# A change to a kernel

A Trainium2 kernel in raw Bass. Each change is traced through the code before it is run; then its result is given, and at the end why.

## The inputs

From the reference program:

~~~python
kernel_name = 'mk_cond_seq_d1_seqx_r8_de44b3'
~~~

The reference program's inputs, by name, type and shape:

~~~text
x: float32 [8, 128, 256]
pos_BxS: int32 [8, 128]
cond_2048: float32 [8, 256]
L0_cond_ln1_w: float32 [256]
L0_cond_ln1_tw: float32 [256, 256]
L0_cond_ln2_w: float32 [256]
L0_cond_ln2_tw: float32 [256, 256]
L0_cond_Wq: float32 [256, 256]
L0_cond_Wk: float32 [32, 256]
L0_cond_Wv: float32 [32, 256]
L0_cond_Wo: float32 [256, 256]
L0_cond_Wg: float32 [1024, 256]
L0_cond_Wu: float32 [1024, 256]
L0_cond_Wd: float32 [256, 1024]
~~~

## The kernel

This version passes the check below. Parts that the changes do not touch are left out, as marked.

~~~python
from contextlib import ExitStack
import numpy as np
import concourse.bass as bass
from concourse import mybir
F32 = mybir.dt.float32
F32R = mybir.dt.float32r
I32 = mybir.dt.int32
ALU = mybir.AluOpType
ACT = mybir.ActivationFunctionType
AX = mybir.AxisListType
P = 128
B, S, D = 8, 128, 256
HEADS, HD = 8, 32
INTER = 1024
EPS = 1e-6
ROPE_BASE = 10000.0
T = B * S
KT = D // P
QKV = HEADS * HD + 2 * HD
NR = HEADS + 1
HALF = HD // 2
PAIRS = B // 2
HT = T // 2
HB = B // 2
IT = INTER // P
WIDE = 512
SCALE = float(np.float32(1.0) / np.sqrt(np.float32(HD)))
TWO_PI = 2.0 * np.pi
def _cut(x, bits):
    e = np.floor(np.log2(x)) - (bits - 1)
    return float(np.floor(x / 2.0 ** e) * 2.0 ** e)
# ... lines 32 to 34 left out
ROUND = 1.5 * 2.0 ** 23
COARSE = 256.0
PI_LOW = float(np.nextafter(np.float32(np.pi), np.float32(0)))
C_COND, C_LN1, C_LN2, C_FREQ = 0, KT * B, KT * B + KT, KT * B + 2 * KT
C_SMALL = C_FREQ + HALF
C_IDENT, C_MASK, C_SEL = 0, P, P + HEADS
C_CONST = C_SEL + 2 * P
CHUNKS = 1 + 3 * (IT // 2)
W_RING = 6
WARM_UPS = (9, 7, 2)
STACK = 3
KD = STACK * HD
QK_RING = 4
TAB_STEPS = 13
ACT_WEIGHTS = (2, 1, 1, 0, 0, 1, 0, 2)
POOL_WEIGHTS = (1, 1, 1, 0, 0, 0, 0, 1)
SIN_TABLE = "trig_and_small"
MROWS = 2 * 2 * HEADS
assert KD + MROWS == P
def block_program(nc, smalls, pos, x_t, tw1, tw2, wqkv, weights, consts, out_t):
    with ExitStack() as ctx:
        def sb(name, shape, dt=F32):
            return ctx.enter_context(nc.sbuf_tensor(name, shape, dt))
        def sem(name):
            return ctx.enter_context(nc.semaphore(name))
# ... lines 60 to 67 left out
        w_h = sb("w_h", [P, CHUNKS, WIDE], F32R)
        w_l = sb("w_l", [P, CHUNKS, WIDE], F32R)
        ones = sb("ones", [P, P])
        eps = sb("eps", [P, 1])
        gain1 = sb("gain1", [P, KT, B])
        gain2 = sb("gain2", [P, KT, B])
        norm = sb("norm", [P, KT, HT])
        norm_h = sb("norm_h", [P, KT, T], F32R)
        norm_l = sb("norm_l", [P, KT, T], F32R)
        square = sb("square", [P, KT, HT])
        angle = sb("angle", [P, B, HALF])
        turns = sb("turns", [P, B, HALF])
        wrap = sb("wrap", [P, 2, B, HALF])
        trig = sb("trig", [P, 3, B, HALF])
        rms_ln = sb("rms_ln", [P, B])
        rstd1 = sb("rstd1", [P, B])
        by_cos = sb("by_cos", [P, NR, HD])
        by_sin = sb("by_sin", [P, NR, HD])
        turned = sb("turned", [P, 2, NR, HD])
        parts = sb("parts", [P, 2, NR, STACK, HD], F32R)
# ... lines 88 to 104 left out
        def bank(name):
            return ctx.enter_context(nc.psum_tensor(name, [P, WIDE], F32))
        a_ring = [bank(f"a_ring{i}") for i in range(2)]
        v_ring = [bank(f"v_ring{i}") for i in range(2)]
        s_ring = [bank(f"s_ring{i}") for i in range(2)]
        qkv_bank = bank("qkv_bank")
        pv_bank = bank("pv_bank")
        ld_small, ld_pos, ld_tw1, ld_tw2 = sem("ld_small"), sem("ld_pos"), sem("ld_tw1"), sem("ld_tw2")
        ld_x = [sem(f"ld_x{i}") for i in range(PAIRS)]
        ld_wqkv, ld_const = sem("ld_wqkv"), sem("ld_const")
        ld_w = [sem(f"ld_w{i}") for i in range(W_RING)]
        ones_ready, eps_ready, sel_ready = sem("ones_ready"), sem("eps_ready"), sem("sel_ready")
        scale1_done, scale2_done, gain1_ready, gain2_ready = sem("scale1_done"), sem("scale2_done"), sem("gain1_ready"), sem("gain2_ready")
        tab_step = sem("tab_step")
        trig_ready, table_ready = sem("trig_ready"), sem("table_ready")
        sq_ready, ss_done, ln1_ready, rstd1_ready = sem("sq_ready"), sem("ss_done"), sem("ln1_ready"), sem("rstd1_ready")
        xg_ready, xh_ready, xl_ready = sem("xg_ready"), sem("xh_ready"), sem("xl_ready")
        xg_late_ready, xl_late_ready = sem("xg_late_ready"), sem("xl_late_ready")
        wqkvh_ready, wqkvl_ready = sem("wqkvh_ready"), sem("wqkvl_ready")
        wh_ready, wl_ready = sem("wh_ready"), sem("wl_ready")
        qkv_done, qkv_read = sem("qkv_done"), sem("qkv_read")
        rope_step = sem("rope_step")
        turned_ready, hi_ready, lo_ready = sem("turned_ready"), sem("hi_ready"), sem("lo_ready")
        lo0_ready = sem("lo0_ready")
        a_full, a_free = sem("a_full"), sem("a_free")
        v_full, v_free = sem("v_full"), sem("v_free")
        top_hi, top_ready, rows_ready, top_t_ready = sem("top_hi"), sem("top_ready"), sem("rows_ready"), sem("top_t_ready")
        s_full, s_free = sem("s_full"), sem("s_free")
        pv_done, sumln_ready, suminv_ready, ctxn_ready, ctxh_ready, ctxl_ready = (
            sem("pv_done"), sem("sumln_ready"), sem("suminv_ready"), sem("ctxn_ready"), sem("ctxh_ready"), sem("ctxl_ready"))
        wo1_done, x2_ready = sem("wo1_done"), sem("x2_ready")
        sq2_ready, xg2_ready, rstd2_ready = sem("sq2_ready"), sem("xg2_ready"), sem("rstd2_ready")
        h2_ready, h2h_ready, h2l_ready = sem("h2_ready"), sem("h2h_ready"), sem("h2l_ready")
        acth_ready, actl_ready = sem("acth_ready"), sem("actl_ready")
        down_done = sem("down_done")
        down0_done = sem("down0_done")
        y_ready, stored = sem("y_ready"), sem("stored")
        ident = const[:, C_IDENT:C_IDENT + P]
        def toks(b, n=1):
            return slice(b * S, (b + n) * S)
        def half(h):
            return slice(h * HT, (h + 1) * HT)
        def gate_chunk(i):
            return 1 + 3 * (i // 2)
        def qkv_of(b):
            return {1: s_ring[1], 2: s_ring[0]}.get(b, qkv_bank)
        def pv_of(b):
            return qkv_bank if b >= B - 3 and b % 2 else pv_bank
        A_ORDER, V_ORDER = [], []
# ... lines 154 to 166 left out
        A_AT = {k: n for n, k in enumerate(A_ORDER)}
        V_AT = {k: n for n, k in enumerate(V_ORDER)}
# ... lines 169 to 171 left out
        def _(sp):
# ... lines 173 to 186 left out
            for n, (m, cols) in enumerate(y_parts):
                sp.wait_ge(y_ready, n + 1)
                sp.dma_start(od[:, m, cols], x[:, m, cols]).then_inc(stored, 16)
            sp.wait_ge(stored, 16 * len(y_parts))
        @block.tensor
        def _(pe):
            def a_slot(key):
                n = A_AT[key]
                if n >= 2:
                    pe.wait_ge(a_free, n - 1)
                return a_ring[n % 2]
            def v_slot(key):
                n = V_AT[key]
                if n >= 2:
                    pe.wait_ge(v_free, n - 1)
                return v_ring[n % 2]
            def three_pass(dst, pairs, first=True, last=True):
                terms = [t for wh, wl, xh, xl in pairs for t in ((wh, xh), (wh, xl), (wl, xh))]
                for n, (w, d) in enumerate(terms):
                    mm = pe.matmul(dst, w, d, start=first and n == 0, stop=last and n == len(terms) - 1)
                return mm
            def scales(tw, ld, dst, done):
                pe.wait_ge(ld, 16)
                for m in range(KT):
                    for k in range(KT):
                        mm = pe.matmul(dst[:, m * B:(m + 1) * B], tw[:, k, m * P:(m + 1) * P],
                                       small[:, C_COND + k * B:C_COND + (k + 1) * B], start=k == 0, stop=k == KT - 1)
                mm.then_inc(done, 1)
# ... lines 215 to 229 left out
            def turn_key(b):
                pe.wait_ge(hi_ready, 2 * (b + 1))
                if b == 0:
                    pe.wait_ge(lo0_ready, 2)
                else:
                    pe.wait_ge(lo_ready, 2 * b)
                dst = a_slot(("k", b))
                pe.transpose(dst[0:KD, 0:S], parts[:, b % 2, HEADS, :, :].rearrange("p a d -> p (a d)").bitcast(F32),
                             ident).then_inc(a_full, 1)
            def turn_queries(b, g):
                dst = a_slot(("q", b, g))
                for j in range(4):
                    mm = pe.transpose(dst[0:KD, j * S:(j + 1) * S],
                                      parts[:, b % 2, 4 * g + j, :, :].rearrange("p a d -> p (a d)").bitcast(F32), ident)
                mm.then_inc(a_full, 1)
            def scores(b, g):
                pe.wait_ge(a_free, A_AT[("q", b, g)] + 1)
                dst = v_slot(("s1", b, g))
                for j in range(4):
                    mm = pe.matmul(dst[:, j * S:(j + 1) * S], q_t[0:KD, b % QK_RING, 4 * g + j, :], k_t[0:KD, b % QK_RING, :],
                                   start=True, stop=True)
                mm.then_inc(v_full, 1)
            def turn_top(p):
                pe.wait_ge(top_ready, p + 1)
                dst = a_slot(("top", p))
                pe.matmul(dst[KD:P, 0:S], top_parts[:, p % 2, :, :, :].rearrange("p a b h -> p (a b h)").bitcast(F32),
                          ident, start=True, stop=True, tile_position=(0, KD)).then_inc(a_full, 1)
            def scores_t(b, g):
                pe.wait_ge(rows_ready, 2 * b + g + 1)
                n = 2 * b + g
                if n >= 2:
                    pe.wait_ge(s_free, n - 1)
                elif n == 0:
                    pe.wait_ge(qkv_read, 3)
                dst = s_ring[n % 2][:, :]
                heads = slice(4 * g, 4 * g + 4)
                pe.matmul(dst, k_t[:, b % QK_RING, :], q_t[:, b % QK_RING, heads, :].rearrange("p h t -> p (h t)"),
                          start=True, stop=True).then_inc(s_full, 1)
            def values(b):
                pe.wait_ge(s_free, 2 * b + 2)
                if b == B - 3:
                    pe.wait_ge(qkv_read, B)
                elif b >= 1:
                    pe.wait_ge(ctxn_ready, b if b < B - 3 else b - 1)
                for n, w in enumerate((v[:, b, :], ones[:, 0:HD])):
                    for t in range(KT):
                        for j in range(4):
                            at = n * KT * S + t * S
                            mm = pe.matmul(pv_of(b)[HD * j:HD * (j + 1), at:at + S], w, prob[:, b % 2, 4 * t + j, :],
                                           start=True, stop=True, tile_position=(0, HD * j))
                mm.then_inc(pv_done, 1)
            def out_project(h, m):
                pe.wait_ge(wl_ready, 1)
                pe.wait_ge(ctxh_ready, HB * (h + 1))
                pe.wait_ge(ctxl_ready, HB * (h + 1))
                dst = pv_of(B - 2 + m) if h else v_slot(("wo", h, m))
                cols = [slice(k * D + m * P, k * D + (m + 1) * P) for k in range(KT)]
                three_pass(dst[:, :], [(w_h[:, 0, cols[k]], w_l[:, 0, cols[k]], ctx_h[:, k, half(h)], ctx_l[:, k, half(h)])
                                       for k in range(KT)]).then_inc(wo1_done if h else v_full, 1)
            def sum_squares(h):
                dst = a_slot(("ss", h))
                for k in range(KT):
                    pe.wait_ge(sq2_ready, KT * h + k + 1)
                    mm = pe.matmul(dst[:, :], ones[:, :], square[:, k, :], start=k == 0, stop=k == KT - 1)
                mm.then_inc(a_full, 1)
            def gate_up(h, i):
                if i == 0:
                    pe.wait_ge(h2h_ready, KT * (h + 1))
                    pe.wait_ge(h2l_ready, KT * (h + 1))
                pe.wait_ge(wl_ready, gate_chunk(i) + 2)
                for slot, key, n, full in ((a_slot, "g", gate_chunk(i), a_full), (v_slot, "u", gate_chunk(i) + 1, v_full)):
                    dst = slot((key, h, i))
                    cols = [slice(k * 2 * P + i % 2 * P, k * 2 * P + i % 2 * P + P) for k in range(KT)]
                    three_pass(dst[:, :], [(w_h[:, n, cols[k]], w_l[:, n, cols[k]], norm_h[:, k, half(h)], norm_l[:, k, half(h)])
                                           for k in range(KT)]).then_inc(full, 1)
            def down(h, i):
                n = h * IT + i
                chunk = gate_chunk(i) + 2
                pe.wait_ge(wl_ready, chunk + 1)
                pe.wait_ge(actl_ready, n + 1)
                if i == 0 and h == 0:
                    pe.wait_ge(s_free, 2 * B)
                if i == 0 and h == 1:
                    pe.wait_ge(y_ready, KT)
                for m in range(KT):
                    r = slice(i % 2 * D + m * P, i % 2 * D + (m + 1) * P)
                    mm = three_pass(s_ring[m][:, :], [(w_h[:, chunk, r], w_l[:, chunk, r], act_h[:, n % 3, :], act_l[:, n % 3, :])],
                                    first=i == 0, last=i == IT - 1)
                    if m == 0 and i == IT - 1:
                        mm.then_inc(down0_done, 1)
                mm.then_inc(down_done, 1)
            def warm_up(n):
                for _ in range(n):
                    pe.matmul(s_ring[0][:, 0:P], ones[:, :], ones[:, :], start=True, stop=True)
            def first_squares(p):
                pe.wait_ge(sq_ready, p + 1)
                for b in range(2):
                    for k in range(KT):
                        mm = pe.matmul(pv_bank[:, 2 * p + b:2 * p + b + 1], square[:, k, toks(2 * (p % 2) + b)], ones[:, 0:1],
                                       start=k == 0, stop=k == KT - 1)
                mm.then_inc(ss_done, 1)
            pe.wait_ge(ones_ready, 1)
            warm_up(WARM_UPS[0])
            pe.wait_ge(ld_small, 16)
# ... lines 334 to 371 left out
                    values(s - 3)
                if s < B - 2:
                    scores(s, 1)
            turn_top(PAIRS - 1)
            out_project(0, 0)
            scores_t(B - 3, 0)
            out_project(0, 1)
            scores_t(B - 3, 1)
            scores_t(B - 2, 0)
            scores_t(B - 2, 1)
            sum_squares(0)
            values(B - 3)
            values(B - 2)
            scores_t(B - 1, 0)
            scores_t(B - 1, 1)
            gate_up(0, 0)
            values(B - 1)
            gate_up(0, 1)
            out_project(1, 0)
            out_project(1, 1)
            for h in range(2):
                for i in range(IT):
                    if h == 1 or i >= 2:
                        gate_up(h, i)
                    if i >= 2:
                        down(h, i - 2)
                    if h == 0 and i == 4:
                        sum_squares(1)
                down(h, IT - 2)
                down(h, IT - 1)
        @block.scalar
        def _(act_e):
            act_e.dma_start(pos_i[:, :], pos).then_inc(ld_pos, 16)
            def copy(dst, src):
                return nc.scalar.activation(dst, src, ACT.Copy)
            def cut_x(p):
                if p < 2:
                    act_e.wait_ge(xg_ready, p + 1)
                else:
                    act_e.wait_ge(xg_late_ready, p - 1)
                copy(norm_h[:, :, toks(2 * p, 2)], norm[:, :, toks(2 * (p % 2), 2)]).then_inc(xh_ready, 1)
            def square_x(p):
                act_e.wait_ge(ld_x[p], 16)
                if p >= 2:
                    act_e.wait_ge(ss_done, p - 1)
                nc.scalar.activation(square[:, :, toks(2 * (p % 2), 2)], x[:, :, toks(2 * p, 2)], ACT.Square).then_inc(sq_ready, 1)
            def cut_weight(n):
                act_e.wait_ge(ld_w[n % W_RING], 16 * (n // W_RING + 1))
                copy(w_h[:, n, :], w_s[:, n % W_RING, :]).then_inc(wh_ready, 1)
            def take(key):
                n = A_AT[key]
                act_e.wait_ge(a_full, n + 1)
                return a_ring[n % 2]
            def take_key(b):
                if b >= QK_RING:
                    act_e.wait_ge(s_full, 2 * (b - QK_RING) + 2)
                src = take(("k", b))
                copy(k_t[0:KD, b % QK_RING, :], src[0:KD, 0:S]).then_inc(a_free, 1)
            def take_queries(b, g):
                src = take(("q", b, g))
                copy(q_t[0:KD, b % QK_RING, 4 * g:4 * g + 4, :],
                     src[0:KD, :].rearrange("p (h t) -> p h t", h=4)).then_inc(a_free, 1)
            def take_top(p):
                src = take(("top", p))
                if p >= 2:
                    act_e.wait_ge(rows_ready, 4 * (p - 1))
                copy(top_t[KD:P, p % 2, :], src[KD:P, 0:S]).then_inc(a_free, 1)
            def exps(b, g):
                if b >= 2 and g == 0:
                    act_e.wait_ge(pv_done, b - 1)
                n = 2 * b + g
                act_e.wait_ge(s_full, n + 1)
                nc.scalar.activation(prob[:, b % 2, 4 * g:4 * g + 4, :], s_ring[n % 2][:, :].rearrange("p (h t) -> p h t", h=4),
                                     ACT.Exp, scale=SCALE).then_inc(s_free, 1)
            def invert_sums(b):
                act_e.wait_ge(pv_done, b + 1)
                if b >= 1:
                    act_e.wait_ge(suminv_ready, b)
                nc.scalar.activation(sum_ln[:, :], pv_of(b)[:, KT * S:2 * KT * S], ACT.Ln).then_inc(sumln_ready, 1)
                act_e.wait_ge(sumln_ready, b + 1)
                if b >= 2:
                    act_e.wait_ge(ctxn_ready, b - 1)
                nc.scalar.activation(sum_inv[:, b % 2, :], sum_ln[:, :], ACT.Exp, scale=-1.0).then_inc(suminv_ready, 1)
            def cut_ctx(b):
                act_e.wait_ge(ctxn_ready, b + 1)
                copy(ctx_h[:, :, toks(b)], ctx_n[:, b % 2, :, :]).then_inc(ctxh_ready, 1)
            def square_x2(h, m):
                if h:
                    act_e.wait_ge(a_full, A_AT[("ss", 0)] + 1)
                    act_e.wait_ge(x2_ready, m + 1)
                else:
                    act_e.wait_ge(ss_done, PAIRS)
                    act_e.wait_ge(v_free, V_AT[("wo", 0, m)] + 1)
                nc.scalar.activation(square[:, m, :], x[:, m, half(h)], ACT.Square).then_inc(sq2_ready, 1)
            def root2(h):
                src = take(("ss", h))
                if h:
                    act_e.wait_ge(h2_ready, KT * h)
                nc.scalar.activation(rstd2[:, :], src[:, :], ACT.Ln, scale=1.0 / D, bias=eps[:, 0:1]).then_inc(a_free, 1)
                act_e.wait_ge(a_free, A_AT[("ss", h)] + 1)
                nc.scalar.activation(rstd2[:, :], rstd2[:, :], ACT.Exp, scale=-0.5).then_inc(rstd2_ready, 1)
            def cut_h2(h):
                for k in range(KT):
                    act_e.wait_ge(h2_ready, KT * h + k + 1)
                    copy(norm_h[:, k, half(h)], norm[:, k, :]).then_inc(h2h_ready, 1)
            def silu(h, i):
                n = h * IT + i
                src = take(("g", h, i))
                if n >= 2:
                    act_e.wait_ge(v_free, V_AT[("u",) + divmod(n - 2, IT)] + 1)
                nc.scalar.activation(gate[:, n % 2, :], src[:, :], ACT.Silu).then_inc(a_free, 1)
            def root1(p):
                act_e.wait_ge(ss_done, p + 1)
                r = slice(2 * p, 2 * p + 2)
                nc.scalar.activation(rms_ln[:, r], pv_bank[:, r], ACT.Ln, scale=1.0 / D, bias=eps[:, 0:1]).then_inc(ln1_ready, 1)
                act_e.wait_ge(ln1_ready, p + 1)
                nc.scalar.activation(rstd1[:, r], rms_ln[:, r], ACT.Exp, scale=-0.5).then_inc(rstd1_ready, 1)
            def cut_weights(n):
                for i in range(n):
                    if chunk[0] < CHUNKS:
                        cut_weight(chunk[0])
                        chunk[0] += 1
# ... lines 494 to 496 left out
            act_e.wait_ge(ld_wqkv, 16)
            copy(wqkv_h[:, :, :], wqkv_s[:, :, :]).then_inc(wqkvh_ready, 1)
            cut_x(0)
            act_e.wait_ge(tab_step, TAB_STEPS)
            nc.scalar.activation(trig[:, 0:2, :, :], wrap[:, :, :, :], ACT.Sin).then_inc(trig_ready, 1)
            nc.scalar.activation(trig[:, 2, :, :], wrap[:, 0, :, :], ACT.Sin, scale=-1.0).then_inc(trig_ready, 1)
            nc.scalar.preload_act_table_set("natural_log_exp_and_others")
            root1(0)
# ... lines 505 to 509 left out
            for s in range(B):
# ... lines 511 to 530 left out
                if s == 1:
# ... lines 532 to 534 left out
                    for r in range(0, QK_RING, 2):
                        copy(k_t[KD:P, r:r + 2, :], const[KD:P, C_SEL:C_SEL + 2 * P].rearrange("p (b n) -> p b n", b=2)).then_inc(sel_ready, 1)
                if s == 2:
                    root1(3)
                cut_weights(ACT_WEIGHTS[s])
            invert_sums(B - 4)
            take_top(PAIRS - 1)
            exps(B - 3, 0)
            square_x2(0, 0)
            exps(B - 3, 1)
            square_x2(0, 1)
            exps(B - 2, 0)
            cut_ctx(B - 4)
            exps(B - 2, 1)
            root2(0)
            invert_sums(B - 3)
            cut_h2(0)
            exps(B - 1, 0)
            exps(B - 1, 1)
            cut_ctx(B - 3)
            invert_sums(B - 2)
            cut_ctx(B - 2)
            invert_sums(B - 1)
            cut_ctx(B - 1)
            for h in range(2):
                for i in range(IT):
                    silu(h, i)
                    if h == 0 and i < 3:
                        cut_weights(2)
                    if h == 0 and i == 2:
                        square_x2(1, 0)
                        square_x2(1, 1)
                    if h == 0 and i == 4:
                        root2(1)
                        cut_h2(1)
        @block.vector
        def _(dve):
            ve = nc.vector
            table = [0]
            def tab(ins):
                table[0] += 1
                ins.then_inc(tab_step, 1)
                dve.wait_ge(tab_step, table[0])
            def count_turns(count_scale):
                tab(ve.tensor_scalar(turns[:, :, :], angle[:, :, :], count_scale, ROUND, ALU.mult, ALU.add))
                tab(ve.tensor_scalar(turns[:, :, :], turns[:, :, :], -ROUND, None, ALU.add))
            def take_turns(unit):
                for part in (PI_1, PI_2, PI_3):
                    tab(ve.scalar_tensor_tensor(out=angle[:, :, :], in0=turns[:, :, :], scalar=-part * unit,
                                                in1=angle[:, :, :], op0=ALU.mult, op1=ALU.add))
            def gain(scale, c_ln, dst, done, ready):
                dve.wait_ge(done, 1)
                for k in range(KT):
                    ve.tensor_scalar(dst[:, k, :], scale[:, k * B:(k + 1) * B], 1.0, small[:, c_ln + k:c_ln + k + 1],
                                     ALU.add, ALU.mult).then_inc(ready, 1)
            def gain_x(p):
                r = toks(2 * p, 2)
                dve.wait_ge(ld_x[p], 16)
                dve.wait_ge(gain1_ready, KT)
                ve.tensor_tensor(norm[:, :, toks(2 * (p % 2), 2)].rearrange("p k (b t) -> p k b t", b=2),
                                 x[:, :, r].rearrange("p k (b t) -> p k b t", b=2),
                                 gain1[:, :, 2 * p:2 * p + 2].unsqueeze(3).to_broadcast([P, KT, 2, S]),
                                 ALU.mult).then_inc(xg_ready, 1)
            def rest_x(p):
                r = toks(2 * p, 2)
                dve.wait_ge(xh_ready, p + 1)
                ve.tensor_tensor(norm_l[:, :, r], norm[:, :, toks(2 * (p % 2), 2)], norm_h[:, :, r].bitcast(F32), ALU.subtract).then_inc(xl_ready, 1)
            def rotate(b):
                s = b % 2
                dve.wait_ge(qkv_done, b + 1)
                if b >= 2:
                    if b >= 3:
                        dve.wait_ge(lo_ready, 2 * (b - 2))
                    dve.wait_ge(a_full, A_AT[("q", b - 2, 1)] + 1)
                bank_b = qkv_of(b)
                src = bank_b[:, 0:NR * HD].rearrange("p (h a d) -> p h a d", h=NR, a=2)
                if b == 0:
                    dve.wait_ge(trig_ready, 2)
                ve.tensor_tensor(by_cos[:, :, :].rearrange("p h (a d) -> p h a d", a=2), src,
                                 trig[:, 1, b, :].unsqueeze(1).unsqueeze(1).to_broadcast([P, NR, 2, HALF]),
                                 ALU.mult).then_inc(rope_step, 1)
                dve.wait_ge(rstd1_ready, b // 2 + 1)
                for a, sine in ((0, 2), (1, 0)):
                    ve.scalar_tensor_tensor(out=by_sin[:, :, :].rearrange("p h (a d) -> p h a d", a=2)[:, :, a, :], in0=src[:, :, 1 - a, :],
                                            scalar=rstd1[:, b:b + 1], in1=trig[:, sine, b, :].unsqueeze(1).to_broadcast([P, NR, HALF]),
                                            op0=ALU.mult, op1=ALU.mult).then_inc(rope_step, 1)
                ve.tensor_scalar(v[:, b, :], bank_b[:, NR * HD:QKV], rstd1[:, b:b + 1], None, ALU.mult).then_inc(qkv_read, 1)
                dve.wait_ge(rope_step, 3 * (b + 1))
                ve.scalar_tensor_tensor(out=turned[:, s, :, :], in0=by_cos[:, :, :], scalar=rstd1[:, b:b + 1], in1=by_sin[:, :, :],
                                        op0=ALU.mult, op1=ALU.add).then_inc(turned_ready, 1)
                dve.wait_ge(turned_ready, b + 1)
                ve.tensor_copy(parts[:, s, HEADS, 0:2, :],
                               turned[:, s, HEADS, :].unsqueeze(1).to_broadcast([P, 2, HD])).then_inc(hi_ready, 1)
                ve.tensor_copy(parts[:, s, 0:HEADS, 0:STACK:2, :],
                               turned[:, s, 0:HEADS, :].unsqueeze(2).to_broadcast([P, HEADS, 2, HD])).then_inc(hi_ready, 1)
            def rest_turned0():
                for n, (heads, lo) in enumerate(((slice(HEADS, NR), 2), (slice(0, HEADS), 1))):
                    dve.wait_ge(hi_ready, n + 1)
                    ve.tensor_tensor(parts[:, 0, heads, lo, :], turned[:, 0, heads, :],
                                     parts[:, 0, heads, 0, :].bitcast(F32), ALU.subtract).then_inc(lo0_ready, 1)
            def maxima(b, g):
                n = V_AT[("s1", b, g)]
                dve.wait_ge(v_full, n + 1)
                if g == 0 and b >= 4:
                    dve.wait_ge(top_ready, b // 2 - 1)
                ve.tensor_reduce(top[:, b // 2 % 2, b % 2, 4 * g:4 * g + 4],
                                 v_ring[n % 2][:, :].rearrange("p (h k) -> p h k", h=4), AX.X, ALU.max).then_inc(v_free, 1)
            def cut_top(p):
                dve.wait_ge(v_free, V_AT[("s1", 2 * p + 1, 1)] + 1)
                if p >= 2:
                    dve.wait_ge(a_full, A_AT[("top", p - 2)] + 1)
                ve.tensor_copy(top_parts[:, p % 2, 0, :, :], top[:, p % 2, :, :]).then_inc(top_hi, 1)
                dve.wait_ge(top_hi, p + 1)
                ve.tensor_tensor(top_parts[:, p % 2, 1, :, :], top[:, p % 2, :, :],
                                 top_parts[:, p % 2, 0, :, :].bitcast(F32), ALU.subtract).then_inc(top_ready, 1)
            def norm_ctx(b):
                dve.wait_ge(suminv_ready, b + 1)
                if b >= 2:
                    dve.wait_ge(ctxh_ready, b - 1)
                    dve.wait_ge(ctxl_ready, b - 1)
                ve.tensor_tensor(ctx_n[:, b % 2, :, :].rearrange("p k t -> p (k t)"), pv_of(b)[:, 0:KT * S],
                                 sum_inv[:, b % 2, :], ALU.mult).then_inc(ctxn_ready, 1)
            def residual1(h, m):
                if h:
                    dve.wait_ge(wo1_done, m + 1)
                    src, done = pv_of(B - 2 + m), x2_ready
                else:
                    n = V_AT[("wo", 0, m)]
                    dve.wait_ge(v_full, n + 1)
                    src, done = v_ring[n % 2], v_free
                ve.tensor_tensor(x[:, m, half(h)], src[:, :], x[:, m, half(h)], ALU.add).then_inc(done, 1)
            def scale_h2(h):
                dve.wait_ge(rstd2_ready, h + 1)
                for k in range(KT):
                    dve.wait_ge(xg2_ready, KT * h + k + 1)
                    ve.tensor_tensor(norm[:, k, :], norm[:, k, :], rstd2[:, :], ALU.mult).then_inc(h2_ready, 1)
            def rest_h2(h):
                for k in range(KT):
                    dve.wait_ge(h2h_ready, KT * h + k + 1)
                    ve.tensor_tensor(norm_l[:, k, half(h)], norm[:, k, :], norm_h[:, k, half(h)].bitcast(F32),
                                     ALU.subtract).then_inc(h2l_ready, 1)
            def activate(h, i):
                n = h * IT + i
# ... lines 678 to 680 left out
                if n >= 3:
                    dve.wait_ge(down_done, n - 2)
                ve.tensor_tensor(act[:, n % 2, :], v_ring[at % 2][:, :], gate[:, n % 2, :], ALU.mult).then_inc(v_free, 1)
                dve.wait_ge(v_free, at + 1)
                ve.tensor_copy(act_h[:, n % 3, :], act[:, n % 2, :]).then_inc(acth_ready, 1)
                dve.wait_ge(acth_ready, n + 1)
                ve.tensor_tensor(act_l[:, n % 3, :], act[:, n % 2, :], act_h[:, n % 3, :].bitcast(F32),
                                 ALU.subtract).then_inc(actl_ready, 1)
            def residual2(h):
                for m, cols in y_parts[:KT] if h == 0 else y_parts[KT:]:
                    if m == 0:
                        dve.wait_ge(down0_done, h + 1)
                    else:
                        dve.wait_ge(down_done, IT * (h + 1))
                    ve.tensor_tensor(x[:, m, cols], s_ring[m][:, cols.start - h * HT:cols.stop - h * HT], x[:, m, cols],
                                     ALU.add).then_inc(y_ready, 1)
            ve.memset(eps[:, :], EPS).then_inc(eps_ready, 1)
            dve.wait_ge(ld_pos, 16)
# ... lines 699 to 706 left out
            gain_x(0)
            ve.tensor_scalar(turns[:, :, :], angle[:, :, :], float(np.pi / 2), -TWO_PI, ALU.is_gt, ALU.mult).then_inc(table_ready, 1)
            tab(ve.tensor_scalar(wrap[:, 0, :, :], angle[:, :, :], PI_LOW, -PI_LOW, ALU.min, ALU.max))
            dve.wait_ge(table_ready, 1)
            ve.scalar_tensor_tensor(out=angle[:, :, :], in0=angle[:, :, :], scalar=float(np.pi / 2), in1=turns[:, :, :],
                                    op0=ALU.add, op1=ALU.add).then_inc(table_ready, 1)
            dve.wait_ge(table_ready, 2)
            tab(ve.tensor_scalar(wrap[:, 1, :, :], angle[:, :, :], PI_LOW, -PI_LOW, ALU.min, ALU.max))
# ... lines 715 to 724 left out
                    rotate(s + 1)
                maxima(s, 0)
                maxima(s, 1)
                if s % 2:
                    cut_top(s // 2)
            norm_ctx(B - 4)
            residual1(0, 0)
            residual1(0, 1)
            scale_h2(0)
            norm_ctx(B - 3)
            rest_h2(0)
            norm_ctx(B - 2)
            norm_ctx(B - 1)
            for h in range(2):
                for i in range(IT):
                    activate(h, i)
                    if h == 0 and i == 1:
                        residual1(1, 0)
                        residual1(1, 1)
                    if h == 0 and i == 4:
# ... lines 745 to 748 left out
        def _(pool):
            gp = nc.gpsimd
            gp.memset(ones[:, :], 1.0).then_inc(ones_ready, 1)
            def rest_weight(n):
                pool.wait_ge(wh_ready, n + 1)
                gp.tensor_tensor(w_l[:, n, :], w_s[:, n % W_RING, :], w_h[:, n, :].bitcast(F32), ALU.subtract).then_inc(wl_ready, 1)
            def gain_x(p):
                r = toks(2 * p, 2)
                pool.wait_ge(ld_x[p], 16)
                pool.wait_ge(gain1_ready, KT)
                pool.wait_ge(xh_ready, p - 1)
                if p == 2:
                    pool.wait_ge(xl_ready, 1)
                else:
                    pool.wait_ge(xl_late_ready, 1)
                gp.tensor_tensor(norm[:, :, toks(2 * (p % 2), 2)].rearrange("p k (b t) -> p k b t", b=2),
                                 x[:, :, r].rearrange("p k (b t) -> p k b t", b=2),
                                 gain1[:, :, 2 * p:2 * p + 2].unsqueeze(3).to_broadcast([P, KT, 2, S]),
                                 ALU.mult).then_inc(xg_late_ready, 1)
            def rest_x(p):
                r = toks(2 * p, 2)
                pool.wait_ge(xh_ready, p + 1)
                gp.tensor_tensor(norm_l[:, :, r], norm[:, :, toks(2 * (p % 2), 2)], norm_h[:, :, r].bitcast(F32), ALU.subtract).then_inc(xl_late_ready, 1)
            def rest_turned(b):
                if b >= 2:
                    pool.wait_ge(a_full, A_AT[("q", b - 2, 1)] + 1)
                for n, (heads, lo) in enumerate(((slice(HEADS, NR), 2), (slice(0, HEADS), 1))):
                    pool.wait_ge(hi_ready, 2 * b + n + 1)
                    gp.tensor_tensor(parts[:, b % 2, heads, lo, :], turned[:, b % 2, heads, :],
                                     parts[:, b % 2, heads, 0, :].bitcast(F32), ALU.subtract).then_inc(lo_ready, 1)
            def spread_top(b, last):
                p = b // 2
                pool.wait_ge(*last)
                pool.wait_ge(a_free, A_AT[("top", p)] + 1)
                if b >= QK_RING:
                    pool.wait_ge(s_full, 2 * (b - QK_RING) + 2)
                for g in range(2):
                    heads = slice(4 * g, 4 * g + 4)
                    gp.tensor_tensor(q_t[KD:P, b % QK_RING, heads, :], top_t[KD:P, p % 2, :].unsqueeze(1).to_broadcast([MROWS, 4, S]),
                                     const[KD:P, C_MASK + 4 * g:C_MASK + 4 * g + 4].unsqueeze(2).to_broadcast([MROWS, 4, S]),
                                     ALU.mult).then_inc(rows_ready, 1)
                pool.wait_ge(rows_ready, 2 * b + 2)
            def rest_ctx(b):
                pool.wait_ge(ctxh_ready, b + 1)
                gp.tensor_tensor(ctx_l[:, :, toks(b)], ctx_n[:, b % 2, :, :], ctx_h[:, :, toks(b)].bitcast(F32),
                                 ALU.subtract).then_inc(ctxl_ready, 1)
            def gain_x2(h):
                if h:
                    pool.wait_ge(h2l_ready, KT)
                for k in range(KT):
                    if h:
                        pool.wait_ge(x2_ready, k + 1)
                    else:
                        pool.wait_ge(v_free, V_AT[("wo", 0, k)] + 1)
                    gp.tensor_tensor(norm[:, k, :].rearrange("p (b t) -> p b t", b=HB), x[:, k, half(h)].rearrange("p (b t) -> p b t", b=HB),
                                     gain2[:, k, HB * h:HB * (h + 1)].unsqueeze(2).to_broadcast([P, HB, S]),
                                     ALU.mult).then_inc(xg2_ready, 1)
            pool.wait_ge(wqkvh_ready, 1)
            gp.tensor_tensor(wqkv_l[:, :, :], wqkv_s[:, :, :], wqkv_h[:, :, :].bitcast(F32), ALU.subtract).then_inc(wqkvl_ready, 1)
            gain_x(2)
            rest_x(1)
            gain_x(3)
            chunk = 0
            for s in range(B):
                if s == 2:
                    pool.wait_ge(ld_const, 16)
                if s == B - 1:
                    rest_ctx(s - 4)
                    last = (ctxl_ready, s - 3)
                if s >= 2 and s % 2:
                    spread_top(s - 2, last)
                if s + 1 < B:
                    rest_turned(s + 1)
                    last = (lo_ready, 2 * (s + 1))
                if s >= 2 and s % 2 == 0:
                    spread_top(s - 2, last)
                if s < 2:
                    rest_x(s + 2)
                if 4 <= s < B - 1:
                    rest_ctx(s - 4)
                    last = (ctxl_ready, s - 3)
                for _ in range(POOL_WEIGHTS[s]):
                    rest_weight(chunk)
                    chunk += 1
                    last = (wl_ready, chunk)
            spread_top(B - 2, last)
            pool.wait_ge(gain2_ready, KT)
            gain_x2(0)
            spread_top(B - 1, (xg2_ready, KT))
            for b in range(B - 4, B - 1):
                rest_ctx(b)
            for n in range(chunk, chunk + 2):
                rest_weight(n)
            rest_ctx(B - 1)
            for n in range(chunk + 2, CHUNKS):
                rest_weight(n)
            gain_x2(1)
def kernel(x, pos_BxS, cond_2048, L0_cond_ln1_w, L0_cond_ln1_tw, L0_cond_ln2_w, L0_cond_ln2_tw,
           L0_cond_Wq, L0_cond_Wk, L0_cond_Wv, L0_cond_Wo, L0_cond_Wg, L0_cond_Wu, L0_cond_Wd):
    import concourse.bacc as _bacc
    from concourse import mybir as _mybir
    from concourse.bass_utils import run_bass_kernel_spmd as _run
    def rows(a):
        a = np.asarray(a)
        return a.reshape(KT, P, -1).transpose(1, 0, 2).reshape(P, -1)
    def turned(a):
        return np.ascontiguousarray(np.asarray(a).T)
    freq = (np.float32(1.0) / np.float32(ROPE_BASE) ** (np.arange(0, HD, 2, dtype=np.float32) / np.float32(HD))).astype(np.float32)
    const = np.zeros((P, C_CONST), np.float32)
    const[:, C_IDENT:C_IDENT + P] = np.eye(P, dtype=np.float32)
    for r in range(MROWS):
        const[KD + r, C_MASK + r % HEADS] = -1.0
        b = r // HEADS % 2
        const[KD + r, C_SEL + b * P:C_SEL + (b + 1) * P] = 1.0
    w_gate, w_up, w_down = rows(turned(L0_cond_Wg)), rows(turned(L0_cond_Wu)), np.asarray(L0_cond_Wd).T
    chunks = [rows(turned(L0_cond_Wo))]
    for c in range(IT // 2):
        for w in (w_gate, w_up):
            chunks.append(w.reshape(P, KT, INTER)[:, :, 2 * P * c:2 * P * (c + 1)].reshape(P, WIDE))
        chunks.append(w_down[2 * P * c:2 * P * (c + 1)].reshape(2, P, D).transpose(1, 0, 2).reshape(P, WIDE))
    arrays = {
        "smalls": np.concatenate([rows(turned(cond_2048)), rows(np.asarray(L0_cond_ln1_w)[:, None]),
                                  rows(np.asarray(L0_cond_ln2_w)[:, None]), np.broadcast_to(freq, (P, HALF))], axis=1),
        "pos": turned(pos_BxS),
        "x_t": turned(np.asarray(x).reshape(T, D)),
        "tw1": turned(L0_cond_ln1_tw),
        "tw2": turned(L0_cond_ln2_tw),
        "wqkv": np.concatenate([turned(L0_cond_Wq), turned(L0_cond_Wk), turned(L0_cond_Wv)], axis=1),
        "weights": np.stack(chunks, axis=1),
        "consts": const,
    }
    nc = _bacc.Bacc("TRN2", target_bir_lowering=False, num_devices=1)
    feeds, args = {}, []
    for name, a in arrays.items():
        a = np.ascontiguousarray(a)
        feeds[f"in_{name}"] = a
        args.append(nc.dram_tensor(f"in_{name}", a.shape, _mybir.dt.from_np(a.dtype), kind="ExternalInput").ap())
    out = nc.dram_tensor("out_t", (D, T), _mybir.dt.float32, kind="ExternalOutput").ap()
    block_program(nc, *args, out)
    r = _run(nc, [feeds], core_ids=[0])
    return np.ascontiguousarray(np.asarray(r.results[0]["out_t"]).T).reshape(B, S, D)
~~~

## The check

Each version is built for the chip and then run in the instruction-level simulator with its race detector on. The run must end, and the outputs must be finite and agree with the reference within bounds. A version can fail by a data race, a semaphore race, a deadlock, NaN or inf, wrong values, a read of memory that it has not written, or a refusal by the build. The simulator fills memory that was never written with NaN and refuses most reads of bytes that still belong to an earlier tile.

## Change 1, to the kernel above

~~~diff
--- before.py
+++ after.py
@@ -47,7 +47,7 @@
 QK_RING = 4
 TAB_STEPS = 13
 ACT_WEIGHTS = (2, 1, 1, 0, 0, 1, 0, 2)
-POOL_WEIGHTS = (1, 1, 1, 0, 0, 0, 0, 1)
+POOL_WEIGHTS = (1, 1, 0, 0, 0, 0, 0, 1)
 SIN_TABLE = "trig_and_small"
 MROWS = 2 * 2 * HEADS
 assert KD + MROWS == P
@@ -75,6 +75,8 @@
         norm_h = sb("norm_h", [P, KT, T], F32R)
         norm_l = sb("norm_l", [P, KT, T], F32R)
         square = sb("square", [P, KT, HT])
+        square_h, square_l = sb("square_h", [P, HT], F32R), sb("square_l", [P, HT], F32R)
+        ones_r = sb("ones_r", [P, P], F32R)
         angle = sb("angle", [P, B, HALF])
         turns = sb("turns", [P, B, HALF])
         wrap = sb("wrap", [P, 2, B, HALF])
@@ -114,6 +116,7 @@
         ld_wqkv, ld_const = sem("ld_wqkv"), sem("ld_const")
         ld_w = [sem(f"ld_w{i}") for i in range(W_RING)]
         ones_ready, eps_ready, sel_ready = sem("ones_ready"), sem("eps_ready"), sem("sel_ready")
+        onesr_ready = sem("onesr_ready")
         scale1_done, scale2_done, gain1_ready, gain2_ready = sem("scale1_done"), sem("scale2_done"), sem("gain1_ready"), sem("gain2_ready")
         tab_step = sem("tab_step")
         trig_ready, table_ready = sem("trig_ready"), sem("table_ready")
@@ -134,6 +137,7 @@
             sem("pv_done"), sem("sumln_ready"), sem("suminv_ready"), sem("ctxn_ready"), sem("ctxh_ready"), sem("ctxl_ready"))
         wo1_done, x2_ready = sem("wo1_done"), sem("x2_ready")
         sq2_ready, xg2_ready, rstd2_ready = sem("sq2_ready"), sem("xg2_ready"), sem("rstd2_ready")
+        sq2sum_ready, sq2h_ready, sq2l_ready = sem("sq2sum_ready"), sem("sq2h_ready"), sem("sq2l_ready")
         h2_ready, h2h_ready, h2l_ready = sem("h2_ready"), sem("h2h_ready"), sem("h2l_ready")
         acth_ready, actl_ready = sem("acth_ready"), sem("actl_ready")
         down_done = sem("down_done")
@@ -286,22 +290,31 @@
                 cols = [slice(k * D + m * P, k * D + (m + 1) * P) for k in range(KT)]
                 three_pass(dst[:, :], [(w_h[:, 0, cols[k]], w_l[:, 0, cols[k]], ctx_h[:, k, half(h)], ctx_l[:, k, half(h)])
                                        for k in range(KT)]).then_inc(wo1_done if h else v_full, 1)
-            def sum_squares(h):
-                dst = a_slot(("ss", h))
+            def sum_squares():
+                dst = a_slot(("ss", 0))
                 for k in range(KT):
-                    pe.wait_ge(sq2_ready, KT * h + k + 1)
+                    pe.wait_ge(sq2_ready, k + 1)
                     mm = pe.matmul(dst[:, :], ones[:, :], square[:, k, :], start=k == 0, stop=k == KT - 1)
                 mm.then_inc(a_full, 1)
+            def sum_squares_cut():
+                pe.wait_ge(onesr_ready, 1)
+                pe.wait_ge(sq2h_ready, 1)
+                pe.wait_ge(sq2l_ready, 1)
+                dst = a_slot(("ss", 1))
+                pe.matmul(dst[:, :], ones_r[:, :], square_h[:, :], start=True, stop=False)
+                pe.matmul(dst[:, :], ones_r[:, :], square_l[:, :], start=False, stop=True).then_inc(a_full, 1)
             def gate_up(h, i):
-                if i == 0:
-                    pe.wait_ge(h2h_ready, KT * (h + 1))
-                    pe.wait_ge(h2l_ready, KT * (h + 1))
                 pe.wait_ge(wl_ready, gate_chunk(i) + 2)
                 for slot, key, n, full in ((a_slot, "g", gate_chunk(i), a_full), (v_slot, "u", gate_chunk(i) + 1, v_full)):
                     dst = slot((key, h, i))
                     cols = [slice(k * 2 * P + i % 2 * P, k * 2 * P + i % 2 * P + P) for k in range(KT)]
-                    three_pass(dst[:, :], [(w_h[:, n, cols[k]], w_l[:, n, cols[k]], norm_h[:, k, half(h)], norm_l[:, k, half(h)])
-                                           for k in range(KT)]).then_inc(full, 1)
+                    for k in range(KT):
+                        if i == 0 and key == "g":
+                            pe.wait_ge(h2h_ready, KT * h + k + 1)
+                            pe.wait_ge(h2l_ready, KT * h + k + 1)
+                        mm = three_pass(dst[:, :], [(w_h[:, n, cols[k]], w_l[:, n, cols[k]], norm_h[:, k, half(h)], norm_l[:, k, half(h)])],
+                                        first=k == 0, last=k == KT - 1)
+                    mm.then_inc(full, 1)
             def down(h, i):
                 n = h * IT + i
                 chunk = gate_chunk(i) + 2
@@ -378,8 +391,8 @@
             out_project(0, 1)
             scores_t(B - 3, 1)
             scores_t(B - 2, 0)
+            sum_squares()
             scores_t(B - 2, 1)
-            sum_squares(0)
             values(B - 3)
             values(B - 2)
             scores_t(B - 1, 0)
@@ -396,7 +409,7 @@
                     if i >= 2:
                         down(h, i - 2)
                     if h == 0 and i == 4:
-                        sum_squares(1)
+                        sum_squares_cut()
                 down(h, IT - 2)
                 down(h, IT - 1)
         @block.scalar
@@ -547,8 +560,8 @@
             cut_ctx(B - 4)
             exps(B - 2, 1)
             root2(0)
+            cut_h2(0)
             invert_sums(B - 3)
-            cut_h2(0)
             exps(B - 1, 0)
             exps(B - 1, 1)
             cut_ctx(B - 3)
@@ -564,6 +577,10 @@
                     if h == 0 and i == 2:
                         square_x2(1, 0)
                         square_x2(1, 1)
+                        act_e.wait_ge(ones_ready, 1)
+                        copy(ones_r[:, :], ones[:, :]).then_inc(onesr_ready, 1)
+                        act_e.wait_ge(sq2sum_ready, 1)
+                        copy(square_h[:, :], square[:, 0, :]).then_inc(sq2h_ready, 1)
                     if h == 0 and i == 4:
                         root2(1)
                         cut_h2(1)
@@ -613,25 +630,23 @@
                 ve.tensor_tensor(by_cos[:, :, :].rearrange("p h (a d) -> p h a d", a=2), src,
                                  trig[:, 1, b, :].unsqueeze(1).unsqueeze(1).to_broadcast([P, NR, 2, HALF]),
                                  ALU.mult).then_inc(rope_step, 1)
+                for a, sine in ((0, 2), (1, 0)):
+                    ve.tensor_tensor(by_sin[:, :, :].rearrange("p h (a d) -> p h a d", a=2)[:, :, a, :], src[:, :, 1 - a, :],
+                                     trig[:, sine, b, :].unsqueeze(1).to_broadcast([P, NR, HALF]), ALU.mult).then_inc(rope_step, 1)
+                dve.wait_ge(rope_step, 3 * (b + 1))
+                ve.tensor_tensor(turned[:, s, :, :], by_cos[:, :, :], by_sin[:, :, :], ALU.add).then_inc(turned_ready, 1)
                 dve.wait_ge(rstd1_ready, b // 2 + 1)
-                for a, sine in ((0, 2), (1, 0)):
-                    ve.scalar_tensor_tensor(out=by_sin[:, :, :].rearrange("p h (a d) -> p h a d", a=2)[:, :, a, :], in0=src[:, :, 1 - a, :],
-                                            scalar=rstd1[:, b:b + 1], in1=trig[:, sine, b, :].unsqueeze(1).to_broadcast([P, NR, HALF]),
-                                            op0=ALU.mult, op1=ALU.mult).then_inc(rope_step, 1)
                 ve.tensor_scalar(v[:, b, :], bank_b[:, NR * HD:QKV], rstd1[:, b:b + 1], None, ALU.mult).then_inc(qkv_read, 1)
-                dve.wait_ge(rope_step, 3 * (b + 1))
-                ve.scalar_tensor_tensor(out=turned[:, s, :, :], in0=by_cos[:, :, :], scalar=rstd1[:, b:b + 1], in1=by_sin[:, :, :],
-                                        op0=ALU.mult, op1=ALU.add).then_inc(turned_ready, 1)
                 dve.wait_ge(turned_ready, b + 1)
-                ve.tensor_copy(parts[:, s, HEADS, 0:2, :],
-                               turned[:, s, HEADS, :].unsqueeze(1).to_broadcast([P, 2, HD])).then_inc(hi_ready, 1)
-                ve.tensor_copy(parts[:, s, 0:HEADS, 0:STACK:2, :],
-                               turned[:, s, 0:HEADS, :].unsqueeze(2).to_broadcast([P, HEADS, 2, HD])).then_inc(hi_ready, 1)
+                ve.tensor_scalar(parts[:, s, HEADS, 0:2, :], turned[:, s, HEADS, :].unsqueeze(1).to_broadcast([P, 2, HD]),
+                                 rstd1[:, b:b + 1], None, ALU.mult).then_inc(hi_ready, 1)
+                ve.tensor_scalar(parts[:, s, 0:HEADS, 0:STACK:2, :], turned[:, s, 0:HEADS, :].unsqueeze(2).to_broadcast([P, HEADS, 2, HD]),
+                                 rstd1[:, b:b + 1], None, ALU.mult).then_inc(hi_ready, 1)
             def rest_turned0():
                 for n, (heads, lo) in enumerate(((slice(HEADS, NR), 2), (slice(0, HEADS), 1))):
                     dve.wait_ge(hi_ready, n + 1)
-                    ve.tensor_tensor(parts[:, 0, heads, lo, :], turned[:, 0, heads, :],
-                                     parts[:, 0, heads, 0, :].bitcast(F32), ALU.subtract).then_inc(lo0_ready, 1)
+                    ve.scalar_tensor_tensor(out=parts[:, 0, heads, lo, :], in0=turned[:, 0, heads, :], scalar=rstd1[:, 0:1],
+                                            in1=parts[:, 0, heads, 0, :].bitcast(F32), op0=ALU.mult, op1=ALU.subtract).then_inc(lo0_ready, 1)
             def maxima(b, g):
                 n = V_AT[("s1", b, g)]
                 dve.wait_ge(v_full, n + 1)
@@ -731,8 +746,8 @@
             residual1(0, 0)
             residual1(0, 1)
             scale_h2(0)
+            rest_h2(0)
             norm_ctx(B - 3)
-            rest_h2(0)
             norm_ctx(B - 2)
             norm_ctx(B - 1)
             for h in range(2):
@@ -774,8 +789,8 @@
                     pool.wait_ge(a_full, A_AT[("q", b - 2, 1)] + 1)
                 for n, (heads, lo) in enumerate(((slice(HEADS, NR), 2), (slice(0, HEADS), 1))):
                     pool.wait_ge(hi_ready, 2 * b + n + 1)
-                    gp.tensor_tensor(parts[:, b % 2, heads, lo, :], turned[:, b % 2, heads, :],
-                                     parts[:, b % 2, heads, 0, :].bitcast(F32), ALU.subtract).then_inc(lo_ready, 1)
+                    gp.scalar_tensor_tensor(out=parts[:, b % 2, heads, lo, :], in0=turned[:, b % 2, heads, :], scalar=rstd1[:, b:b + 1],
+                                            in1=parts[:, b % 2, heads, 0, :].bitcast(F32), op0=ALU.mult, op1=ALU.subtract).then_inc(lo_ready, 1)
             def spread_top(b, last):
                 p = b // 2
                 pool.wait_ge(*last)
@@ -805,6 +820,12 @@
                                      ALU.mult).then_inc(xg2_ready, 1)
             pool.wait_ge(wqkvh_ready, 1)
             gp.tensor_tensor(wqkv_l[:, :, :], wqkv_s[:, :, :], wqkv_h[:, :, :].bitcast(F32), ALU.subtract).then_inc(wqkvl_ready, 1)
+            def add_squares2():
+                pool.wait_ge(sq2_ready, 2 * KT)
+                gp.tensor_tensor(square[:, 0, :], square[:, 0, :], square[:, 1, :], ALU.add).then_inc(sq2sum_ready, 1)
+            def rest_squares2():
+                pool.wait_ge(sq2h_ready, 1)
+                gp.tensor_tensor(square_l[:, :], square[:, 0, :], square_h[:, :].bitcast(F32), ALU.subtract).then_inc(sq2l_ready, 1)
             gain_x(2)
             rest_x(1)
             gain_x(3)
@@ -815,12 +836,10 @@
                 if s == B - 1:
                     rest_ctx(s - 4)
                     last = (ctxl_ready, s - 3)
-                if s >= 2 and s % 2:
-                    spread_top(s - 2, last)
                 if s + 1 < B:
                     rest_turned(s + 1)
                     last = (lo_ready, 2 * (s + 1))
-                if s >= 2 and s % 2 == 0:
+                if s >= 2:
                     spread_top(s - 2, last)
                 if s < 2:
                     rest_x(s + 2)
@@ -837,12 +856,14 @@
             spread_top(B - 1, (xg2_ready, KT))
             for b in range(B - 4, B - 1):
                 rest_ctx(b)
-            for n in range(chunk, chunk + 2):
+            for n in range(chunk, chunk + 3):
                 rest_weight(n)
             rest_ctx(B - 1)
-            for n in range(chunk + 2, CHUNKS):
+            for n in range(chunk + 3, CHUNKS):
                 rest_weight(n)
+            add_squares2()
             gain_x2(1)
+            rest_squares2()
 def kernel(x, pos_BxS, cond_2048, L0_cond_ln1_w, L0_cond_ln1_tw, L0_cond_ln2_w, L0_cond_ln2_tw,
            L0_cond_Wq, L0_cond_Wk, L0_cond_Wv, L0_cond_Wo, L0_cond_Wg, L0_cond_Wu, L0_cond_Wd):
     import concourse.bacc as _bacc
~~~

### Trace

1. The hunks, in order.
   - `POOL_WEIGHTS[2]` goes 1 to 0.
   - New SBUF: `square_h`, `square_l` [128,512] F32R and `ones_r` [128,128] F32R. New semaphores: `onesr_ready`, `sq2sum_ready`, `sq2h_ready`, `sq2l_ready`.
   - PE: `sum_squares` serves half 0 only; `sum_squares_cut` serves half 1 in F32R; `gate_up` waits for `h2h_ready`/`h2l_ready` per k; `sum_squares()` moves ahead of `scores_t(B - 2, 1)`.
   - ACT: `cut_h2(0)` moves ahead of `invert_sums(B - 3)`; copies to `ones_r` and `square_h` are added at h=0, i=2.
   - DVE: `rotate` applies `rstd1` when writing `parts`; `rest_turned0` multiplies by `rstd1`; `rest_h2(0)` moves ahead of `norm_ctx(B - 3)`.
   - Pool: `rest_turned` uses `scalar_tensor_tensor`; `spread_top` always follows `rest_turned`; weights split 3 and rest; `add_squares2` and `rest_squares2` are added.

2. Weight counts. Pool's loop now cuts 1+1+1 = 3 chunks (0, 1, then 2 at s=7), and `chunk + 3` brings it to 6 before `rest_ctx(B - 1)`, against 4+2 = 6 before. The tail covers 6 to 12, so all 13 are cut once.
   - Does a consumer starve? ACT's loop cuts 2+1+1+0+0+1+0+2 = 7, so `wh_ready` 6 is available for chunk 5. A reload of ring slot 0 for chunk 6 would need only chunk 0 done; the SP lines that guard the reload are left out.
   - `gate_up(0, 0)` waits `wl_ready` 3, met at s=7. `out_project(0, 0)` needs 1. No wait asks for something behind itself.

3. `rotate`, b=0. `trig_ready` 2 precedes all reads of `trig`. Three increments of `rope_step` remain: by_cos plus two by_sin, and the wait is 3, 6, ..., 24. `turned` is then read after `turned_ready` b+1.
   - Is `rstd1` read early? `dve.wait_ge(rstd1_ready, b // 2 + 1)` now stands after `turned` but ahead of `v` and both `parts` writes, so columns 2p, 2p+1 are written.
   - Is the PSUM bank released early? `qkv_read` hangs on the `v` instruction, the last reader; the by_cos and by_sin reads finished under the `rope_step` wait.
   - by_cos and by_sin are not overwritten by `rotate(b+1)` until after `turned_ready` b+1. For `turned` slot reuse, b=3 waits `lo_ready` 2, which is `rest_turned(1)`; b=7 waits 10, `rest_turned(5)`. Slot 0 at b=2 was read by `rest_turned0` on DVE; PE's `turn_key(0)` waits `lo0_ready` 2, and b=2 waits `a_full` for ("q", 0, 1).
   - Values: (cos + sin) × rstd equals cos × rstd + sin × rstd to rounding, and the low part is `turned*rstd - hi`. The by_sin `tensor_tensor` has one PSUM input, the other in SBUF, which the Trainium skill's PSUM page allows (at most one PSUM tensor input for VectorE).

4. Pool `rest_turned`: operands `turned`, `rstd1[:, b:b + 1]`, `parts`, all SBUF, as the PSUM page demands of GpSimd. `rstd1` comes from ACT, and Pool has no direct wait. `hi_ready` 2b+n+1 is raised by a DVE instruction issued after DVE's `rstd1_ready` wait, so the write is ordered through DVE. Later `root1` calls write other columns. Whether the builder accepts `scalar_tensor_tensor` on this engine, the Trainium skill does not say; this remains an unresolved legality risk.

5. `spread_top` at odd s. At s=3: `rest_turned(4)` runs, `last = (lo_ready, 8)`, then `spread_top(1, last)`. Can `rest_turned(s+1)` depend on `spread_top(s-2)`? It needs `rotate(s+1)`, which needs `qkv_done` and `a_full` for ("q", s-1, 1).
   - `take_key(s-1)` waits `s_full` for batch s-5, and `take_key(s)` for s-4; both rows are spread in earlier trips.
   - The printed tail shows `values(s - 3)` in trip s and `scores_t(B - 3, ...)` after the loop, so rows of s-2 serve a later trip. The middle of the PE loop is left out. At s=5, `spread_top(3)` likewise follows `rest_turned(6)`.
   - At s=7 there is no `rest_turned`; `last = (ctxl_ready, 4)` counts `rest_ctx` 0 to 3. At s=2 `last` is set by `rest_turned(3)` before use.

6. `sum_squares()` moved. It waits `sq2_ready` 1 and 2. ACT gives these after `exps(5, 0)` and `exps(5, 1)`, whose scores precede it on PE, and after `residual1(0, m)`, whose `out_project` also precedes. `scores_t(6, 0)`, n=12, waits `s_free` 11, met by `exps(5, 0)`. Neither `scores_t` nor `values` takes an a_ring slot, so the a_ring order is untouched.

7. `cut_h2(0)` and `rest_h2(0)` moved. ACT: `root2(0)`, then `h2_ready` 1, 2. DVE: `scale_h2(0)` takes `rstd2_ready` 1 and Pool's `gain_x2(0)`, which comes after `spread_top(6)`. None of these needs `invert_sums(5)`. DVE's `rest_h2(0)` then needs `h2h_ready`, which ACT raises at once. No circle.
   - Does `cut_h2(0)` overwrite `norm_h` still read by the qkv matmuls? `root2(0)` took `a_full` of ("ss", 0). The deciding qkv calls are in left-out lines, but scores for the last batches precede that point, and PE matmuls complete in program order as the TensorE page states.
   - `values(7)` needs `ctxn_ready` 6, from `norm_ctx(5)`, which now follows `rest_h2(0)`; `gate_up(0, 0)` before it needs only `h2l_ready` 2. That chain advances.

8. `gate_up` split by k. k=0 has first=True, so start on its first term; k=1 has first=False and stops on its last. The six matmuls and flags match the old list. Key "u" runs after "g", whose waits reached KT*h+2.

9. New half-1 sum. ACT at i=2 has issued weights 11 and 12, so `wh_ready` reaches 13 and Pool can finish `rest_weight(12)`. `add_squares2` waits `sq2_ready` 4, both written just before on ACT. ACT then waits `sq2sum_ready`.
   - Overwriting `square[:, 0, :]` while PE reads it? `square_x2(1, m)` already waited `a_full` of ("ss", 0).
   - Does `rest_squares2` read Pool's own output unsynchronised? It waits `sq2h_ready`, raised by ACT after `sq2sum_ready`, so completion is carried.
   - `gain_x2(1)` in between waits `h2l_ready` 2 and `x2_ready` 1, 2. DVE supplies x2 after `activate(0, 1)`, whose silu and PE's `out_project(1, m)` are ahead of ACT's stall. `ctxl_ready` 8 comes before the last weights. Clear.
   - PE's `sum_squares_cut` waits for all three operands, start then stop in one 512-column bank. `ones_r` is copied after `ones_ready`, and 1.0 survives rounding. Hi plus lo restores the sum.
   - `root2(1)` comes after silu(0, 4), so PE's call at i=4 is reached.

10. Weighing. SBUF grows by 4.5 KiB. The riskiest new access is Pool's read of `rstd1`, closed by `pool.wait_ge(hi_ready, 2 * b + n + 1)`. What remains is the legality of Pool's `scalar_tensor_tensor`, and behind that the unseen loop lines. No fault is shown by the printed lines; the forecast is a pass.

Verdict before the run: it passes the check (chance of passing: 85 in 100).

### Result

The version was refused by the build.

~~~text
ValueError: I-1781: Engine Pool is invalid for TensorScalarPtr instruction. Must be DVE. A scalar_tensor_tensor runs only on the Vector engine (DVE), and the compiler refuses the program. Use nc.vector.scalar_tensor_tensor
  line 908, in kernel: block_program(nc, *args, out)
  line 763, in block_program: @block.gpsimd
  line 840, in _: rest_turned(s + 1)
  line 792, in rest_turned: gp.scalar_tensor_tensor(out=parts[:, b % 2, heads, lo, :], in0=turned[:, b % 2, heads, :], scalar=rstd1[:, b:b + 1],
~~~

## Trying a fix

Steps 4 and 10 left this risk open: the legality of `scalar_tensor_tensor` on Pool. The I-1781 refusal settles it. Line 792 in `rest_turned`, reached through `rest_turned(s + 1)` at line 840, becomes a TensorScalarPtr instruction, which must be on DVE. The `ve` call in `rest_turned0` is legal. Pool still needs `turned` times `rstd1`, made with instructions that it has.

~~~diff
--- before.py
+++ after.py
@@ -129,4 +129,5 @@
         rope_step = sem("rope_step")
         turned_ready, hi_ready, lo_ready = sem("turned_ready"), sem("hi_ready"), sem("lo_ready")
+        scaled_ready = sem("scaled_ready")
         lo0_ready = sem("lo0_ready")
         a_full, a_free = sem("a_full"), sem("a_free")
@@ -790,6 +791,10 @@
                 for n, (heads, lo) in enumerate(((slice(HEADS, NR), 2), (slice(0, HEADS), 1))):
                     pool.wait_ge(hi_ready, 2 * b + n + 1)
-                    gp.scalar_tensor_tensor(out=parts[:, b % 2, heads, lo, :], in0=turned[:, b % 2, heads, :], scalar=rstd1[:, b:b + 1],
-                                            in1=parts[:, b % 2, heads, 0, :].bitcast(F32), op0=ALU.mult, op1=ALU.subtract).then_inc(lo_ready, 1)
+                    gp.tensor_tensor(turned[:, b % 2, heads, :], turned[:, b % 2, heads, :],
+                                     rstd1[:, b:b + 1].unsqueeze(2).to_broadcast([P, heads.stop - heads.start, HD]),
+                                     ALU.mult).then_inc(scaled_ready, 1)
+                    pool.wait_ge(scaled_ready, 2 * b + n - 1)
+                    gp.tensor_tensor(parts[:, b % 2, heads, lo, :], turned[:, b % 2, heads, :],
+                                     parts[:, b % 2, heads, 0, :].bitcast(F32), ALU.subtract).then_inc(lo_ready, 1)
             def spread_top(b, last):
                 p = b // 2
~~~

Pool then issues only `tensor_tensor` here. The product goes in place: `hi_ready` orders it after DVE's read of the same heads, and `lo_ready` guards the slot's reuse from b=3. `scaled_ready` counts 1 to 14 for b=1 to 7, and no SBUF is added. New risks are the broadcast of a one-column slice and one more semaphore. The move of `spread_top` at odd s still rests on left-out PE lines; a pass is likely. Chance of passing: 84 in 100.

The patched version passed the check.

The patched version passes, so splitting the product from the subtraction cures the fault for the check. The late `rstd1` scaling in `rotate` stays. The price is one more Pool multiply and one more wait for each of the 14 low parts that `rest_turned` makes, and one semaphore. The `ve.scalar_tensor_tensor` in `rest_turned0` needs no mending. The pass also covers the moved `spread_top` calls, though no run tested them alone, and the patched version was not run on a chip.

## Why change 1 failed

The deciding rule is the build's own: a `scalar_tensor_tensor` belongs to the Vector engine, wherever its operands lie. Before the change Pool only subtracted, with `gp.tensor_tensor(..., ALU.subtract)`, because `rotate` had already multiplied `turned` by `rstd1` on DVE. Deferring that multiply moved it into Pool's low part as well. The refusal comes before any run, so no semaphore value or tile value bears on it.

On a chip. The build refuses this version, so no program exists and nothing reaches a chip.

The trace in hindsight. Step 4 stood at the exact line and asked the right question, "Whether the builder accepts `scalar_tensor_tensor` on this engine", after settling that the operands lie in SBUF. Step 10 kept that point open but forecast a pass at 85 in 100, and named the ordering of Pool's `rstd1` read as the riskiest access, though that ordering was sound. Its sentence "No fault is shown by the printed lines" is false: the refused `gp.scalar_tensor_tensor` call is itself a printed line.

The passing kernel gave a warning. Its printed Pool block computes only with `memset` and `tensor_tensor`, while every printed `scalar_tensor_tensor` is issued through `ve`. This is evidence rather than proof, but it marked a new pairing of operation and engine. Since a refusal comes before any run, it should have ranked first.

The multiply did not have to leave Pool. The patched version makes it as a `gp.tensor_tensor` with `rstd1` broadcast, in place in `turned`. That adds a write to `turned`, which is safe because `hi_ready` follows DVE's read of the same heads and the slot's next writer at b=3 and later waits for `lo_ready`.

The recounts of steps 2, 5 and 10 agree with the code: 13 weight chunks, `lo_ready` 8 at s=3, and 4.5 KiB of growth per partition. The weight split, the moved sums and the new half-1 sum stand unchanged in the patched version, which passed.

To carry over. When a change issues `scalar_tensor_tensor` from the Pool block, the build refuses it, whatever memory its operands lie in. When a change gives an engine an operation that no printed line ran there, treat its legality as the first risk, ahead of ordering and values.
